# A change to a kernel

A Trainium2 kernel in raw Bass. Each change is traced through the code before it is run; then its result is given, and at the end why.

## The inputs

From the reference program:

~~~python
kernel_name = 'mk_rec_standalone_d1_rec_r8_6f8892'
~~~

The reference program's inputs, by name, type and shape:

~~~text
r_num_feat1: float32 [2048]
r_num_feat2: float32 [2048]
r_score: float32 [2048]
r_user_id: int32 [2048]
r_cand_item_id: int32 [2048]
r_cand_item_cat: int32 [2048]
r_exp_item_id: int32 [2048, 200]
r_exp_item_cat: int32 [2048, 200]
r_ipv_item_id: int32 [2048, 200]
r_ipv_item_cat: int32 [2048, 200]
L0_rec_emb_item_id: float32 [12500, 64]
L0_rec_emb_item_cat: float32 [1000, 32]
L0_rec_emb_user: float32 [12500, 32]
L0_rec_att_w1: float32 [384, 96]
L0_rec_att_b1: float32 [96]
L0_rec_att_w2: float32 [96, 1]
L0_rec_att_b2: float32 [1]
L0_rec_fc1_w: float32 [322, 200]
L0_rec_fc1_b: float32 [200]
L0_rec_bn1_g: float32 [200]
L0_rec_bn1_b: float32 [200]
L0_rec_bn1_m: float32 [200]
L0_rec_bn1_v: float32 [200]
L0_rec_fc2_w: float32 [200, 80]
L0_rec_fc2_b: float32 [80]
L0_rec_bn2_g: float32 [80]
L0_rec_bn2_b: float32 [80]
L0_rec_bn2_m: float32 [80]
L0_rec_bn2_v: float32 [80]
L0_rec_fc3_w: float32 [80, 1]
L0_rec_fc3_b: float32 [1]
~~~

## The kernel

This version passes the check below. Parts that the changes do not touch are left out, as marked.

~~~python
import concourse.bass as bass
from concourse import mybir
from contextlib import ExitStack
B, L = 2048, 200
D_ID, D_CAT, D_USER = 64, 32, 32
D = D_ID + D_CAT
H1, H2 = 200, 80
BN_EPS = 1e-5
P = 128
SEQS = 2
GB = 16
QUARTERS = P // (SEQS * GB)
LQ = L // QUARTERS
SQ = SEQS * QUARTERS
GROUPS = B // GB
ROW = SEQS * L
TB = 4
BATCHES = [(a, min(TB, LQ - a)) for a in range(0, LQ, TB)]
NB = len(BATCHES)
LC = 10
NC = LQ // LC
PARTS = 3
TBLOCK = 2
# ... lines 24 to 38 stand in the diff
NT = 512
def build(nc, feat1, feat2, score, user_id, cand_id, cand_cat, seq_id, seq_cat,
          emb_id, emb_cat, emb_user, att_w1, att_b1, att_w2, att_b2,
          fc1_w, fc1_b, bn1_g, bn1_b, bn1_m, bn1_v, fc2_w, fc2_b, bn2_g, bn2_b, bn2_m, bn2_v,
          fc3_w, fc3_b, out):
    f32, i32 = mybir.dt.float32, mybir.dt.int32
    ALU, ACT, AX = mybir.AluOpType, mybir.ActivationFunctionType, mybir.AxisListType.X
    bf16, f16 = mybir.dt.bfloat16, mybir.dt.float16
# ... lines 47 to 55 stand in the diff
            return ctx.enter_context(nc.sbuf_tensor(name, shape, dt))
        def pb(name, shape):
            return ctx.enter_context(nc.psum_tensor(name, shape, f32))
        def sem(name):
            return ctx.enter_context(nc.semaphore(name))
# ... lines 61 to 67 stand in the diff
        w2 = sb("w2", [D, 1])
        w2_cols = sb("w2_cols", [D, GB // COLS, P // COLS])
        b2 = sb("b2", [P, 1])
        idx_small = sb("idx_small", [P, 3, CH], i32)
        idx_neg = sb("idx_neg", [P, 3, CH])
        idx_wrapped = sb("idx_wrapped", [P, 3, CH])
# ... lines 74 to 97 stand in the diff
        seq_area = sb("seq_area", [P, GB * SQ * LQ])
        seqT = seq_area[0:D, :].rearrange("d (b q l) -> d b q l", b=GB, q=SQ)
        w_row = sb("w_row", [D, GB, D])
        hid = sb("hid", [D, HB, ROW])
        neg_max = sb("neg_max", [P, SEQS])
        exp_sum = sb("exp_sum", [P, SEQS])
# ... lines 104 to 110 stand in the diff
        def behind_seq(lanes, width):
            used[0] += width
            assert used[0] <= GB * SQ * LQ
            return seq_area[0:lanes, used[0] - width:used[0]]
# ... lines 115 to 126 left out
        score_s = sb("score_s", [P, CH])
        fin = sb("fin", [P, 8, CH])
        tp = [pb(f"tp{u}", [P, TB, P]) for u in range(2)]
        hp = [pb(f"hp{u}", [P, 512]) for u in range(2)]
# ... lines 131 to 145 stand in the diff
        table_ready = sem("table_ready")
        cat_spread = [sem(f"cat_spread{u}") for u in range(2)]
        onehot_ready = sem("onehot_ready")
        cat_put = sem("cat_put")
        cat_taken = sem("cat_taken")
# ... lines 151 to 156 stand in the diff
        setup_step = sem("setup_step")
        att_ready = sem("att_ready")
# ... lines 159 to 162 left out
        idx_loaded = [sem(f"idx_loaded{u}") for u in range(2)]
        idx_step = sem("idx_step")
        idx_ready = sem("idx_ready")
        gathered = [[sem(f"gathered{u}_{j}") for j in range(NB)] for u in range(2)]
        tp_put = sem("tp_put")
        tp_taken = sem("tp_taken")
        w_row_ready = sem("w_row_ready")
        hid_put = sem("hid_put")
# ... lines 171 to 178 left out
        lane_w_ready = sem("lane_w_ready")
        chunk_weighted = sem("chunk_weighted")
        chunk_pooled = sem("chunk_pooled")
# ... lines 182 to 196 left out
        block = ctx.enter_context(nc.Block())
        def groups(eng, body):
            for g in range(PEEL):
                body(g, g % 2, g // 2)
            with eng.Fori(PEEL // 2, GROUPS // 2) as t:
                body(2 * t, 0, t)
                body(2 * t + 1, 1, t)
            body(GROUPS, 0, GROUPS // 2)
        @block.sync
        def _(sp):
            def col(v):
                return v.rearrange("(n a) -> n a", a=1)
            sp.dma_start(idx_small[:, 0, :], cand_id.rearrange("(p c) -> p c", c=CH)).then_inc(small_loaded, 16)
# ... lines 210 to 240 stand in the diff
            sp.dma_start(fc3_s[:, :], fc3_w).then_inc(mlp_loaded, 16)
            sp.dma_start(fc3_bias[:, :], fc3_b.rearrange("(a n) -> a n", a=1).to_broadcast([P, 1])).then_inc(mlp_loaded, 16)
            sp.dma_start(score_s[:, :], score.rearrange("(p c) -> p c", c=CH)).then_inc(mlp_loaded, 16)
            for n, v in enumerate((fc1_b, bn1_g, bn1_b, bn1_m, bn1_v)):
                for c in range(2):
# ... lines 246 to 264 stand in the diff
            sp.dma_start(fc1_s[D_USER:D_USER + 2, :], fc1_w[0:2, :]).then_inc(late_loaded, 16)
            sp.dma_start(fc1_s[0:D_USER, :], fc1_w[2:2 + D_USER, :]).then_inc(late_loaded, 16)
            sp.dma_start(fc1_x[:, :, :], fc1_w[2 + D_USER:, :].rearrange("(a p) n -> p a n", p=D)).then_inc(late_loaded, 16)
            sp.dma_start(fc2_s[:, :, :], fc2_w.rearrange("(a p) n -> p a n", p=H1C)).then_inc(late_loaded, 16)
            sp.wait_ge(fin_step, 6)
# ... lines 270 to 274 left out
        def _(pool):
            def gather(dst, table, at):
                return pool.indirect_dma_start(out=dst, out_offset=None, in_=table,
                                               in_offset=bass.IndirectOffsetOnAxis(ap=at, axis=0))
            pool.memset(ident[:, :], 0.0).then_inc(consts_made, 1)
            pool.memset(shift[:, :], 0.0).then_inc(consts_made, 1)
            pool.wait_ge(consts_made, 1)
# ... lines 282 to 294 stand in the diff
                if isinstance(g, int) and g == 1:
                    pool.wait_ge(candT_put, CH // TB)
# ... lines 297 to 302 stand in the diff
                    if chunks > need and not (isinstance(g, int) and g < 2):
# ... lines 304 to 318 stand in the diff
                    pe.wait_ge(candT_taken, k - 1)
                for i in range(TB):
                    last = nc.tensor.transpose(tp[k % 2][0:D, i, :], cand_rows[:, c + i, :], ident[:, :])
                last.then_inc(candT_put, 1)
            pe.wait_ge(att_ready, 1)
# ... lines 324 to 330 left out
            def add_logits(b, k):
                pe.wait_ge(hid_ready, GB * b + COLS * (k + 1))
                if k == 0 and not (isinstance(b, int) and b == 0):
                    pe.wait_ge(logit_ready, b)
                for c in range(COLS):
                    m = P // COLS
                    last = nc.tensor.matmul(lp[c * m:(c + 1) * m, 0:ROW], w2_cols[:, k, :], hid[:, (COLS * k + c) % HB, :],
                                            start=(k == 0), stop=(k == GB // COLS - 1))
                last.then_inc(logit_add, 1)
            def body(g, u, t):
                first = isinstance(g, int) and g == 0
                second = isinstance(g, int) and g == 1
                last_one = isinstance(g, int) and g == GROUPS
                b = g - 1
                if not first:
                    pe.wait_ge(w_row_ready, b + 1)
                    pe.wait_ge(tp_taken, NB * (b + 1))
# ... lines 348 to 355 left out
                def look_up(j):
# ... lines 357 to 361 left out
                    for i in range(n):
                        at = (a + i - OBLOCKS[m][0][0]) * P
                        for c in range(CC):
                            last = nc.tensor.matmul(cp[(u + j) % 2][:, i * PARTS * D_CAT:(i + 1) * PARTS * D_CAT],
# ... lines 366 to 368 left out
                    last.then_inc(cat_put, 1)
                def spread_weights():
# ... lines 371 to 376 stand in the diff
                        last = nc.tensor.matmul(sp_w, shift[:, P - GB * (q + 1):2 * P - GB * (q + 1)],
# ... lines 378 to 385 stand in the diff
                if not last_one:
                    look_up(0)
                if not first:
                    add_logits(b, GB // COLS - 1)
                if not last_one:
# ... lines 391 to 401 stand in the diff
                        tile = tp[(u + j) % 2]
                        pe.wait_ge(gathered[u][j], 16 * n * (t + 1))
                        pe.wait_ge(cat_taken, k + 1)
                        if not (isinstance(g, int) and g == 0 and j < 2):
                            pe.wait_ge(tp_taken, k - 1)
                        for i in range(n):
# ... lines 408 to 413 stand in the diff
                        else:
                            pe.wait_ge(tp_taken, NB * GROUPS)
# ... lines 416 to 423 stand in the diff
            pe.wait_ge(user_taken, CH // TB)
            pe.wait_ge(poolT_ready, GROUPS)
            for k in range(B // NT):
# ... lines 427 to 439 left out
                for c in range(2):
                    last = nc.tensor.matmul(lp[0:H2, :], fc2_s[:, c, :], h1T[:, c, :], start=(c == 0), stop=(c == 1))
                last.then_inc(h2_put, 1)
            pe.wait_ge(h2_ready, B // NT)
            for c in range(CH):
                last = nc.tensor.matmul(sp_m[:, c:c + 1], h2T[:, c::CH], fc3_s[:, :], start=True, stop=True)
# ... lines 446 to 458 stand in the diff
                               bias=b1[:, :]).then_inc(tgt_taken, 1)
            act.wait_ge(tgt_taken, B // NT)
            def body(g, u, t):
                first = isinstance(g, int) and g == 0
                last_one = isinstance(g, int) and g == GROUPS
                b = g - 1
                if not first:
# ... lines 466 to 477 left out
                    for s in range(SEQS):
                        act.activation(prob[:, s, :], prob[:, s, :], ACT.Exp, bias=neg_max[:, s:s + 1],
                                       accum_out=exp_sum[:, s:s + 1]).then_inc(exp_ready, 1)
                def norm_weights():
                    act.wait_ge(inv_ready, b + 1)
                    for s in range(SEQS):
                        last = act.activation(prob[:, s, :], prob[:, s, :], ACT.Copy, scale=inv_sum[:, s:s + 1])
                    last.then_inc(prob_ready, 1)
                def lane_weights():
                    act.wait_ge(spread_put, b + 1)
# ... lines 488 to 493 stand in the diff
                                   ACT.Copy).then_inc(poolT_ready, 1)
                if not last_one:
                    for j, (a, n) in enumerate(BATCHES):
# ... lines 497 to 505 stand in the diff
                        act.wait_ge(tp_put, NB * g + j + 1)
                        if j == 0 and not first:
                            act.wait_ge(hid_put, GB * g)
# ... lines 509 to 521 stand in the diff
            act.activation(bn1_w[:, 1, :], bn1_w[:, 0, :], ACT.Sqrt).then_inc(bn_sqrt, 1)
# ... lines 523 to 537 left out
        def _(dve):
# ... lines 539 to 545 left out
            for n, size in enumerate(sizes):
                last = nc.vector.tensor_scalar(idx_neg[:, n, :], idx_small[:, n, :], 0.0, float(size), ALU.is_lt, ALU.mult)
            link(last)
            link(nc.vector.tensor_tensor(idx_wrapped[:, :, :], idx_small[:, :, :], idx_neg[:, :, :], ALU.add))
# ... lines 550 to 576 stand in the diff
            link(nc.vector.tensor_copy(cat_parts[:, :, 1, :], cat_left[0]))
            link(nc.vector.tensor_tensor(cat_left[1], cat_left[0], cat_parts[:, :, 1, :], ALU.subtract))
            dve.wait_ge(rows_numbered, 1)
# ... lines 580 to 598 stand in the diff
                first = isinstance(g, int) and g == 0
# ... lines 600 to 605 stand in the diff
                    k = NO * g + m
                    if m >= OB:
                        dve.wait_ge(cat_put, NB * g + TBLOCK * (m - OB + 1))
                    elif not first:
                        dve.wait_ge(cat_put, NB * g)
                    lo = OBLOCKS[m][0][0] * P
                    w = sum(n for _, n in OBLOCKS[m]) * P
                    for c in range(halves[0] * CC // 2, (halves[-1] + 1) * CC // 2):
                        last = nc.vector.tensor_scalar(onehot[m % OB][:, c, 0:w], cat_of[u][:, lo:lo + w],
# ... lines 615 to 617 left out
                def take_cat(j):
                    a, n = BATCHES[j]
                    dve.wait_ge(cat_put, NB * g + j + 1)
                    nc.vector.tensor_reduce(rows[u][:, a:a + n, D_ID:D],
                                            cp[(u + j) % 2][:, 0:n * PARTS * D_CAT].rearrange(
                                                "p (l k d) -> p l d k", k=PARTS, d=D_CAT), AX, ALU.add).then_inc(cat_taken, 1)
# ... lines 624 to 645 stand in the diff
                def behind(j):
# ... lines 647 to 654 stand in the diff
                            make_onehot(kind, (n,))
                def finish_pooling(b):
                    dve.wait_ge(chunk_pooled, NC * (b + 1))
# ... lines 658 to 675 left out
                if not first:
                    dve.wait_ge(logit_ready, b + 1)
                    nc.vector.tensor_reduce(neg_max[:, :], prob[:, :, :], AX, ALU.max, negate=True).then_inc(max_ready, 1)
# ... lines 679 to 681 left out
                if not first:
# ... lines 683 to 689 stand in the diff
                        behind(j)
                else:
                    for c in range(NC):
                        weight_chunk(b, v, c)
                        add_chunk(b, c)
                    finish_pooling(b)
            for g in range(PEEL):
                body(g, g % 2, g // 2)
            with dve.Fori(PEEL // 2, GROUPS // 2 - 1) as t:
                body(2 * t, 0, t)
                body(2 * t + 1, 1, t)
            body(GROUPS - 2, 0, GROUPS // 2 - 1)
            body(GROUPS - 1, 1, GROUPS // 2 - 1)
            body(GROUPS, 0, GROUPS // 2)
            dve.wait_ge(mlp_loaded, MLP_LOADS)
            for src, w in ((bn1, bn1_w), (bn2, bn2_w)):
                last = nc.vector.tensor_scalar(w[:, 0, :], src[:, 4, :], BN_EPS, None, ALU.add)
            last.then_inc(bn_step, 1)
# ... lines 708 to 727 left out
def kernel(**inputs):
# ... lines 729 to 731 left out
    def lanes(exp, ipv):
        x = np.stack([np.asarray(exp), np.asarray(ipv)]).reshape(SEQS, GROUPS, GB, QUARTERS, LQ)
        return x.transpose(1, 0, 3, 2, 4).reshape(GROUPS * P, LQ)
# ... lines 735 to 742 stand in the diff
        given[n] = inputs["L0_rec_" + n]
    arrays, args = {}, []
    for n, a in given.items():
# ... lines 746 to 752 left out
~~~

## The check

Each version is built for the chip and then run in the instruction-level simulator with its race detector on. The run must end, and the outputs must be finite and agree with the reference within bounds. A version can fail by a data race, a semaphore race, a deadlock, NaN or inf, wrong values, a read of memory that it has not written, or a refusal by the build. The simulator fills memory that was never written with NaN and refuses most reads of bytes that still belong to an earlier tile. The race detector takes semaphore waits and drains, with what follows from them, as order. Queue order serves between TensorE's matmuls and transposes, except in the row-tile case below; on another engine it does not order a compute instruction's write after an earlier compute instruction's read, whatever the distance. It also counts as data races, when nothing orders them, two engines on one PSUM bank and 32-partition quadrant, reads included; two matmuls from different row tiles of one tiling mode into one bank and quadrant; and two Pool instructions in which different Q7 cores both read or both write the same 16 partitions, the cores being counted from each operand's start partition. A wait on an engine's compute instruction covers its earlier compute instructions. Most reads of SBUF or PSUM bytes last written under another tensor's name are refused, padding included.

## Change 1, to the kernel above

~~~diff
--- before.py
+++ after.py
@@ -24,15 +24,21 @@
 OB = 3
 OBLOCKS = [BATCHES[m:m + TBLOCK] for m in range(0, NB, TBLOCK)]
 NO = len(OBLOCKS)
-BEHIND = {1: [(3, 0)], 2: [(3, 1)], 3: [(4, 0), ("p", 0)], 4: [(4, 1), ("p", 1)], 5: [(5, 0), ("w", 0)],
-          6: [(5, 1), ("a", 0)], 7: [(6, 0), ("w", 1)], 8: [(6, 1), ("a", 1)], 9: [("w", 2), ("p", 2)],
-          10: [("a", 2)], 11: [("p", 3)]}
+BEHIND = {1: [(3, 0)], 2: [(3, 1)], 3: [(4, 0), ("p", 0)], 4: [(4, 1), ("p", 1)], 5: [(5, 0), ("s", (0, 1))],
+          6: [(5, 1), ("s", (2, 3))], 7: [(6, 0), ("s", (4, 5)), ("a", 0)], 8: [("c", 0), (6, 1), ("s", (6, 7))],
+          9: [("p", 2), ("s", (8, 9)), ("a", 1)], 10: [("s", (10, 11, 12))], 11: [("p", 3), ("s", (13, 14)), ("a", 2)],
+          12: [("s", (15, 16))]}
+PREPARE = 5
+WEIGHT_AFTER = {5: 0, 7: 1, 9: 2}
+KEY = 1024
+WB = 2
+ROUNDS = -(-LQ // 8)
+SORT_STEPS = 4 + 2 * ROUNDS - 1
 TAIL = 3
 COLS = 4
 HB = 8
 PEEL = 4
 AHEAD = 2
-PIECES = 8
 CH = B // P
 EARLY = 3
 H1C = H1 // 2
@@ -47,9 +53,8 @@
     N_ID, N_CAT, N_USER = emb_id.shape[0], emb_cat.shape[0], emb_user.shape[0]
     CC = -(-N_CAT // P)
     FULL = N_CAT // P
-    assert N_CAT <= 2048
-    PW = B * SQ * LQ // (PIECES * P)
-    cat_fixed = nc.dram_tensor("cat_fixed", (GROUPS, LQ * P), f16, kind="Internal").ap()
+    assert N_CAT <= KEY <= 2048 and N_ID * KEY < 1 << 24
+    cat_turned = nc.dram_tensor("cat_turned", (GROUPS, LQ * P), f16, kind="Internal").ap()
     ctx = ExitStack()
     with ctx:
         def sb(name, shape, dt=f32):
@@ -61,7 +66,7 @@
         ident = sb("ident", [P, P])
         shift = sb("shift", [P, 2 * P - GB])
         gather_lanes = sb("gather_lanes", [P, SEQS * GB])
-        w1_abcd = sb("w1_abcd", [D, 4, D])
+        w_prod = sb("w_prod", [D, D])
         w_seq = sb("w_seq", [D, D])
         w_tgt = sb("w_tgt", [D, D])
         b1 = sb("b1", [D, 1])
@@ -74,24 +79,29 @@
         idx_fixed = sb("idx_fixed", [P, 3, CH], i32)
         candT = sb("candT", [D, B])
         tgtT = sb("tgtT", [D, B])
-        user_rows = sb("user_rows", [P, CH, D_USER])
-        late = sb("late", [P, SEQS * B])
-        poolT = late[0:D, :].rearrange("d (s b) -> d s b", s=SEQS)
-        assert 5 * PW <= SEQS * B
-        cat_raw = [late[:, n * PW:(n + 1) * PW].bitcast(i32) for n in range(2)]
-        cat_neg = late[:, 2 * PW:3 * PW]
-        cat_wrapped = late[:, 3 * PW:4 * PW]
-        cat_ok = [late[:, 4 * PW + n * PW // 2:4 * PW + (n + 1) * PW // 2].bitcast(f16) for n in range(2)]
+        poolT = sb("poolT", [D, SEQS, B])
         table_row = sb("table_row", [P, CC])
         table_row_i = sb("table_row_i", [P, CC], i32)
         cat_parts = sb("cat_parts", [P, CC, PARTS, D_CAT], bf16)
         cat_of = [sb(f"cat_of{u}", [P, LQ * P], f16) for u in range(2)]
         onehot = [sb(f"onehot{n}", [P, CC, TBLOCK * TB * P], bf16) for n in range(OB)]
-        idx_raw = [sb(f"idx_raw{u}", [P, LQ], i32) for u in range(2)]
-        grp_neg = sb("grp_neg", [P, LQ])
-        grp_wrapped = sb("grp_wrapped", [P, LQ])
+        idx_raw = [sb(f"idx_raw{u}", [P, 2, LQ], i32) for u in range(2)]
+        grp_neg = sb("grp_neg", [P, 2, LQ])
+        grp_wrapped = sb("grp_wrapped", [P, 2, LQ])
+        grp_ok = grp_neg
+        keys = [sb("keys0", [P, LQ]), grp_wrapped[:, 0, :]]
+        sorted_keys = sb("sorted_keys", [P, ROUNDS * 8])
+        key_i = sb("key_i", [P, LQ], i32)
+        key_hi = sb("key_hi", [P, LQ], i32)
+        is_other = grp_neg[:, 1, :]
+        cat_lane = sb("cat_lane", [P, LQ])
+        cat16 = sb("cat16", [LQ, P], f16)
+        others = sb("others", [P, 1])
+        steps_needed = [sb(f"steps_needed{u}", [1, 1], i32) for u in range(2)]
+        last_item = sb("last_item", [P, D_ID])
         idx = [sb(f"idx{u}", [P, LQ], i32) for u in range(2)]
         rows = [sb(f"rows{u}", [P, LQ, D]) for u in range(2)]
+        user_rows = rows[0][:, 0:CH, 0:D_USER]
         cand_rows = rows[1][:, 0:CH, :]
         cat_table = rows[1][:, 2 * CH:2 * CH + CC, 0:D_CAT]
         cat_left = [rows[1][:, 2 * CH:2 * CH + CC, (1 + n) * D_CAT:(2 + n) * D_CAT] for n in range(2)]
@@ -104,7 +114,8 @@
         inv_sum = sb("inv_sum", [P, SEQS])
         prob = sb("prob", [P, SEQS, L])
         lane_w = sb("lane_w", [P, LQ])
-        weighted = sb("weighted", [P, LC, D])
+        weighted = [sb(f"weighted{n}", [P, LC, D]) for n in range(WB)]
+        w1_abc = weighted[1][0:D, 0:3, :]
         partial = sb("partial", [P, NC, D])
         pooled = sb("pooled", [P, D])
         used = [0]
@@ -131,15 +142,20 @@
         lp = pb("lp", [P, 512])
         cp = [pb(f"cp{u}", [P, 512]) for u in range(2)]
         misc = pb("misc", [P, 512])
+        turned, lane_counts = misc[0:LQ, P:2 * P], misc[0:1, 2 * P:3 * P]
         sp_w, sp_p, sp_m = misc[:, 0:LQ], misc[0:D, 64:64 + SEQS * GB], misc[:, 96:96 + CH]
         consts_made = sem("consts_made")
         att_loaded = sem("att_loaded")
         mlp_loaded = sem("mlp_loaded")
         small_loaded = sem("small_loaded")
-        cat_raw_loaded = [sem(f"cat_raw_loaded{n}") for n in range(2)]
-        cat_step = sem("cat_step")
-        cat_piece_ready = sem("cat_piece_ready")
-        cat_stored = [sem(f"cat_stored{n}") for n in range(PIECES)]
+        sort_step = sem("sort_step")
+        sorted_ready = sem("sorted_ready")
+        cat_lane_ready = sem("cat_lane_ready")
+        turned_put = sem("turned_put")
+        cat16_ready = sem("cat16_ready")
+        cat_stored = sem("cat_stored")
+        count_ready = sem("count_ready")
+        last_item_loaded = sem("last_item_loaded")
         table_loaded = sem("table_loaded")
         table_cleared = sem("table_cleared")
         rows_numbered = sem("rows_numbered")
@@ -151,6 +167,7 @@
         shift_ready = sem("shift_ready")
         small_fixed = sem("small_fixed")
         small_gathered = sem("small_gathered")
+        user_gathered = sem("user_gathered")
         late_loaded = sem("late_loaded")
         user_put = sem("user_put")
         user_taken = sem("user_taken")
@@ -210,31 +227,27 @@
             sp.dma_start(idx_small[:, 1, :], cand_cat.rearrange("(p c) -> p c", c=CH)).then_inc(small_loaded, 16)
             sp.dma_start(idx_small[:, 2, :], user_id.rearrange("(p c) -> p c", c=CH)).then_inc(small_loaded, 16)
             def load_idx(g, u):
-                sp.dma_start(idx_raw[u][:, :], seq_id[bass.ds(g * P, P), :]).then_inc(idx_loaded[u], 16)
+                sp.dma_start(idx_raw[u][:, 0, :], seq_id[bass.ds(g * P, P), :]).then_inc(idx_loaded[u], 16)
+                sp.dma_start(idx_raw[u][:, 1, :], seq_cat[bass.ds(g * P, P), :]).then_inc(idx_loaded[u], 16)
             def spread_cat(g, u):
-                sp.dma_start(cat_of[u][:, :], cat_fixed[bass.ds(g, 1), :].to_broadcast([P, LQ * P])).then_inc(cat_spread[u], 16)
-            def load_piece(n):
-                if n >= 2:
-                    sp.wait_ge(cat_piece_ready, n - 1)
-                sp.dma_start(cat_raw[n % 2], seq_cat[n * P:(n + 1) * P, :]).then_inc(cat_raw_loaded[n % 2], 16)
-            def store_piece(n):
-                sp.wait_ge(cat_piece_ready, n + 1)
-                k = GROUPS // PIECES
-                sp.dma_start(cat_fixed[n * k:(n + 1) * k, :].rearrange("g (r c) -> (g r) c", c=PW),
-                             cat_ok[n % 2]).then_inc(cat_stored[n], 16)
-            load_piece(0)
+                sp.wait_ge(cat16_ready, g + 1)
+                sp.nop(nofuse=True)
+                sp.dma_start(cat_turned[bass.ds(g, 1), :].rearrange("a (l p) -> (a l) p", p=P), cat16[:, :]).then_inc(cat_stored, 16)
+                sp.wait_ge(cat_stored, 16 * (g + 1))
+                sp.nop(nofuse=True)
+                if not (isinstance(g, int) and g < 2):
+                    sp.wait_ge(onehot_ready, NO * (g - 1))
+                    sp.nop(nofuse=True)
+                sp.dma_start(cat_of[u][:, :], cat_turned[bass.ds(g, 1), :].to_broadcast([P, LQ * P])).then_inc(cat_spread[u], 16)
             load_idx(0, 0)
-            load_piece(1)
             load_idx(1, 1)
             sp.wait_ge(table_cleared, 1)
             sp.dma_start(cat_table[:, 0:FULL, :], emb_cat[0:FULL * P, :].rearrange("(c p) d -> p c d", p=P)).then_inc(table_loaded, 16)
             if N_CAT > FULL * P:
                 sp.dma_start(cat_table[0:N_CAT - FULL * P, FULL, :], emb_cat[FULL * P:, :]).then_inc(table_loaded, 16)
-            store_piece(0)
-            sp.wait_ge(cat_stored[0], 16)
-            spread_cat(0, 0)
-            spread_cat(1, 1)
-            sp.dma_start(w1_abcd[:, :, :], att_w1.rearrange("(a p) n -> p a n", p=D)).then_inc(att_loaded, 16)
+            sp.dma_start(last_item[:, :], emb_id[N_ID - 1:N_ID, :].to_broadcast([P, D_ID])).then_inc(last_item_loaded, 16)
+            sp.dma_start(w1_abc, att_w1[0:3 * D, :].rearrange("(a p) n -> p a n", p=D)).then_inc(att_loaded, 16)
+            sp.dma_start(w_prod[:, :], att_w1[3 * D:, :]).then_inc(att_loaded, 16)
             sp.dma_start(b1[:, :], col(att_b1)).then_inc(att_loaded, 16)
             sp.dma_start(w2[:, :], att_w2).then_inc(att_loaded, 16)
             sp.dma_start(b2[:, :], att_b2.rearrange("(a n) -> a n", a=1).to_broadcast([P, 1])).then_inc(att_loaded, 16)
@@ -246,19 +259,19 @@
                     sp.dma_start(bn1[:, n, c:c + 1], col(v)[c * H1C:(c + 1) * H1C, :]).then_inc(mlp_loaded, 16)
             for n, v in enumerate((fc2_b, bn2_g, bn2_b, bn2_m, bn2_v)):
                 sp.dma_start(bn2[:, n, :], col(v)).then_inc(mlp_loaded, 16)
-            for n in range(2, PIECES):
-                load_piece(n)
-                store_piece(n - 1)
-            store_piece(PIECES - 1)
-            for n in range(1, PIECES):
-                sp.wait_ge(cat_stored[n], 16)
-            with sp.Fori(1, GROUPS // 2) as t:
+            def feed(g, u, more=True):
+                if more:
+                    sp.wait_ge(sorted_ready, g + 1)
+                    sp.nop(nofuse=True)
+                    load_idx(g + 2, u)
+                spread_cat(g, u)
+            for g in range(2):
+                feed(g, g)
+            with sp.Fori(1, GROUPS // 2 - 1) as t:
                 for u in range(2):
-                    g = 2 * t + u
-                    sp.wait_ge(idx_ready, g - 1)
-                    load_idx(g, u)
-                    sp.wait_ge(onehot_ready, NO * (g - 1))
-                    spread_cat(g, u)
+                    feed(2 * t + u, u)
+            for g in range(GROUPS - 2, GROUPS):
+                feed(g, g % 2, more=False)
             sp.wait_ge(hid_put, GB * GROUPS)
             sp.dma_start(smallT[D_USER:D_USER + 1, :], feat1.rearrange("(a n) -> a n", a=1)).then_inc(late_loaded, 16)
             sp.dma_start(smallT[D_USER + 1:D_USER + 2, :], feat2.rearrange("(a n) -> a n", a=1)).then_inc(late_loaded, 16)
@@ -282,13 +295,17 @@
             pool.affine_select(out=ident[:, :], in_=ident[:, :], compare_op=ALU.not_equal, fill=1.0, base=0,
                                pattern=[[-1, P]], channel_multiplier=1).then_inc(consts_made, 1)
             pool.iota(table_row_i[:, :], pattern=[[P, CC]], base=0, channel_multiplier=1).then_inc(rows_numbered, 1)
+            pool.wait_ge(last_item_loaded, 16)
             pool.wait_ge(small_fixed, 1)
             for c in range(CH):
                 gather(cand_rows[:, c, 0:D_ID], emb_id, idx_fixed[:, 0, c:c + 1]).then_inc(small_gathered, 16)
                 gather(cand_rows[:, c, D_ID:D], emb_cat, idx_fixed[:, 1, c:c + 1]).then_inc(small_gathered, 16)
-                gather(user_rows[:, c, :], emb_user, idx_fixed[:, 2, c:c + 1]).then_inc(small_gathered, 16)
             def body(g, u, t):
-                if isinstance(g, int) and g >= GROUPS:
+                if isinstance(g, int) and g == GROUPS:
+                    pool.wait_ge(chunk_pooled, NC * (g - 1))
+                    pool.nop(nofuse=True)
+                    for c in range(CH):
+                        gather(user_rows[:, c, :], emb_user, idx_fixed[:, 2, c:c + 1]).then_inc(user_gathered, 16)
                     return
                 pool.wait_ge(idx_ready, g + 1)
                 pool.nop(nofuse=True)
@@ -297,6 +314,9 @@
                     pool.nop(nofuse=True)
                     pool.wait_ge(table_ready, 1)
                     pool.nop(nofuse=True)
+                pool.wait_ge(count_ready, g + 1)
+                pool.nop(nofuse=True)
+                needed = pool.value_load(steps_needed[u][0:1, 0:1])
                 need = 0
                 for j, (a, n) in enumerate(BATCHES):
                     chunks = (a + n + LC - 1) // LC
@@ -304,15 +324,25 @@
                         pool.wait_ge(chunk_pooled, NC * (g - 2) + chunks)
                         pool.nop(nofuse=True)
                         need = chunks
-                    for l in range(a, a + n):
-                        gather(rows[u][:, l, 0:D_ID], emb_id, idx[u][:, l:l + 1]).then_inc(gathered[u][j], 16)
+                    with pool.If(needed > a):
+                        for l in range(a, a + n):
+                            gather(rows[u][:, l, 0:D_ID], emb_id, idx[u][:, l:l + 1]).then_inc(gathered[u][j], 16)
+                    with pool.Else():
+                        pool.tensor_copy(rows[u][:, a:a + n, 0:D_ID],
+                                         last_item[:, :].unsqueeze(1).to_broadcast([P, n, D_ID])).then_inc(gathered[u][j], 16 * n)
             groups(pool, body)
         @block.tensor
         def _(pe):
             pe.wait_ge(table_ready, 1)
             pe.wait_ge(shift_ready, 1)
             pe.wait_ge(consts_made, 3)
-            pe.wait_ge(small_gathered, 16 * 3 * CH)
+            def turn_indices(n):
+                pe.wait_ge(cat_lane_ready, n + 1)
+                pe.nop(nofuse=True)
+                nc.tensor.transpose(turned, cat_lane[:, :], ident[:, :])
+                nc.tensor.transpose(lane_counts, others[:, :], ident[:, :]).then_inc(turned_put, 1)
+            turn_indices(0)
+            pe.wait_ge(small_gathered, 16 * 2 * CH)
             for c in range(0, CH, TB):
                 k = c // TB
                 if k >= 2:
@@ -371,6 +401,9 @@
                     pe.wait_ge(prob_ready, b + 1)
                     if not second:
                         pe.wait_ge(poolT_ready, g - 1)
+                    else:
+                        pe.wait_ge(cat16_ready, 2)
+                        pe.wait_ge(count_ready, 2)
                     if not (isinstance(b, int) and b == 0):
                         pe.wait_ge(lane_w_ready, b)
                     for q in range(SQ):
@@ -378,8 +411,11 @@
                                                 prob[:, q // QUARTERS, (q % QUARTERS) * LQ:(q % QUARTERS + 1) * LQ],
                                                 start=(q == 0), stop=(q == SQ - 1))
                     last.then_inc(spread_put, 1)
-                def gather_pooled(b):
+                def gather_pooled(b, after_turn=True):
                     pe.wait_ge(pooled_ready, b + 1)
+                    if after_turn:
+                        pe.wait_ge(cat16_ready, b + 3)
+                        pe.wait_ge(count_ready, b + 3)
                     if not (isinstance(b, int) and b == 0):
                         pe.wait_ge(poolT_ready, b)
                     nc.tensor.matmul(sp_p, pooled[:, :], gather_lanes[:, :], start=True, stop=True).then_inc(pool_put, 1)
@@ -391,11 +427,18 @@
                     for j in range(1, AHEAD):
                         look_up(j)
                 if not first and not second:
-                    gather_pooled(g - 2)
+                    gather_pooled(g - 2, after_turn=not last_one)
                 if not last_one:
                     for j, (a, n) in enumerate(BATCHES):
                         if j == EARLY and not first:
                             spread_weights()
+                        if j == PREPARE and not (isinstance(g, int) and g == GROUPS - 1):
+                            if first:
+                                pe.wait_ge(cat16_ready, 1)
+                                pe.wait_ge(count_ready, 1)
+                            else:
+                                pe.wait_ge(lane_w_ready, g)
+                            turn_indices(g + 1)
                         if j + AHEAD < NB:
                             look_up(j + AHEAD)
                         k = NB * g + j
@@ -408,6 +451,8 @@
                             last = nc.tensor.transpose(tile[0:D, i, :], rows[u][:, a + i, :], ident[:, :])
                         last.then_inc(tp_put, 1)
                 else:
+                    spread_weights()
+                    pe.wait_ge(user_gathered, 16 * CH)
                     for k in range(CH // TB):
                         if k >= 2:
                             pe.wait_ge(user_taken, k - 1)
@@ -416,8 +461,7 @@
                         for i in range(TB):
                             last = nc.tensor.transpose(tp[k % 2][0:D_USER, i, :], user_rows[:, k * TB + i, :], ident[:, :])
                         last.then_inc(user_put, 1)
-                    spread_weights()
-                    gather_pooled(b)
+                    gather_pooled(b, after_turn=False)
             groups(pe, body)
             pe.wait_ge(mlp_loaded, MLP_LOADS)
             pe.wait_ge(late_loaded, LATE_LOADS)
@@ -446,13 +490,19 @@
             last.then_inc(y_put, 1)
         @block.scalar
         def _(act):
+            def keep_cats(n):
+                act.wait_ge(turned_put, n + 1)
+                if not (isinstance(n, int) and n == 0):
+                    act.wait_ge(cat_stored, 16 * n)
+                act.activation(cat16[:, :], turned, ACT.Copy).then_inc(cat16_ready, 1)
+            keep_cats(0)
             def take_small(k, dst, w, put, taken):
                 act.wait_ge(put, k + 1)
                 act.activation(dst.rearrange("d (p c) -> d c p", c=CH)[:, k * TB:(k + 1) * TB, :],
                                tp[k % 2][0:w, :, :], ACT.Copy).then_inc(taken, 1)
             for k in range(CH // TB):
                 take_small(k, candT[:, :], D, candT_put, candT_taken)
-            act.wait_ge(att_loaded, 64)
+            act.wait_ge(att_loaded, 80)
             for k in range(B // NT):
                 act.wait_ge(tgt_put, k + 1)
                 act.activation(tgtT[:, k * NT:(k + 1) * NT], hp[k % 2][0:D, :], ACT.Identity,
@@ -488,6 +538,16 @@
                     if not (isinstance(b, int) and b == 0):
                         act.wait_ge(pooled_ready, b)
                     act.activation(lane_w[:, :], sp_w, ACT.Copy).then_inc(lane_w_ready, 1)
+                def weight(b, v, c):
+                    act.wait_ge(lane_w_ready, b + 1)
+                    if c >= WB:
+                        act.wait_ge(chunk_pooled, NC * b + c - WB + 1)
+                    elif not (isinstance(b, int) and b == 0):
+                        act.wait_ge(chunk_pooled, NC * b)
+                    for l in range(LC):
+                        last = act.activation(weighted[c % WB][:, l, :], rows[v][:, c * LC + l, :], ACT.Copy,
+                                              scale=lane_w[:, c * LC + l:c * LC + l + 1])
+                    last.then_inc(chunk_weighted, 1)
                 def keep_pooled(b):
                     act.wait_ge(pool_put, b + 1)
                     act.activation(poolT[:, :, bass.ds(b * GB, GB)], sp_p.rearrange("d (s b) -> d s b", s=SEQS),
@@ -497,9 +557,6 @@
                         if j == 1 and not first:
                             norm_weights()
                         if j == 2 and not (isinstance(g, int) and g < 2):
-                            if isinstance(g, int) and g == 2:
-                                for k in range(PIECES):
-                                    act.wait_ge(cat_stored[k], 16)
                             keep_pooled(g - 2)
                         if j == EARLY and not first:
                             lane_weights()
@@ -509,13 +566,17 @@
                         act.activation(seqT[:, :, :, a:a + n].rearrange("d b q l -> d q b l"),
                                        tp[(u + j) % 2][0:D, 0:n, :].rearrange("d l (q b) -> d q b l", q=SQ),
                                        ACT.Copy).then_inc(tp_taken, 1)
+                        if j == PREPARE and not (isinstance(g, int) and g == GROUPS - 1):
+                            keep_cats(g + 1)
+                        if j in WEIGHT_AFTER and not first:
+                            weight(b, 1 - u, WEIGHT_AFTER[j])
                 else:
                     norm_weights()
                     keep_pooled(g - 2)
+                    lane_weights()
                     act.wait_ge(hid_put, GB * GROUPS)
                     for k in range(CH // TB):
                         take_small(k, smallT[0:D_USER, :], D_USER, user_put, user_taken)
-                    lane_weights()
                     keep_pooled(b)
             groups(act, body)
             act.wait_ge(bn_step, 1)
@@ -550,27 +611,63 @@
             for n, size in enumerate(sizes):
                 last = nc.vector.tensor_scalar(idx_fixed[:, n, :], idx_wrapped[:, n, :], 0.0, float(size - 1), ALU.max, ALU.min)
             last.then_inc(small_fixed, 1)
-            def fix_idx(g, u):
-                dve.wait_ge(idx_loaded[u], 8 * (g - u) + 16)
-                nc.vector.tensor_scalar(grp_neg[:, :], idx_raw[u][:, :], 0.0, float(N_ID), ALU.is_lt, ALU.mult).then_inc(idx_step, 1)
-                dve.wait_ge(idx_step, 2 * g + 1)
-                nc.vector.tensor_tensor(grp_wrapped[:, :], idx_raw[u][:, :], grp_neg[:, :], ALU.add).then_inc(idx_step, 1)
-                dve.wait_ge(idx_step, 2 * g + 2)
-                if not (isinstance(g, int) and g < 2):
-                    dve.wait_ge(tp_put, NB * (g - 1))
-                nc.vector.tensor_scalar(idx[u][:, :], grp_wrapped[:, :], 0.0, float(N_ID - 1), ALU.max, ALU.min).then_inc(idx_ready, 1)
-            fix_idx(0, 0)
-            def fix_piece(n):
-                dve.wait_ge(cat_raw_loaded[n % 2], 16 * (n // 2 + 1))
-                nc.vector.tensor_scalar(cat_neg, cat_raw[n % 2], 0.0, float(N_CAT), ALU.is_lt, ALU.mult).then_inc(cat_step, 1)
-                dve.wait_ge(cat_step, 2 * n + 1)
-                nc.vector.tensor_tensor(cat_wrapped, cat_raw[n % 2], cat_neg, ALU.add).then_inc(cat_step, 1)
-                dve.wait_ge(cat_step, 2 * n + 2)
-                if n >= 2:
-                    dve.wait_ge(cat_stored[n - 2], 16)
-                nc.vector.tensor_scalar(cat_ok[n % 2], cat_wrapped, 0.0, float(N_CAT - 1), ALU.max, ALU.min).then_inc(cat_piece_ready, 1)
+            def sort_step_of(n, u, k):
+                V = nc.vector
+                if k == 0:
+                    dve.wait_ge(idx_loaded[u], 16 * (n - u) + 32)
+                    if not (isinstance(n, int) and n == 0):
+                        dve.wait_ge(idx_ready, n)
+                    for c, size in enumerate((N_ID, N_CAT)):
+                        last = V.tensor_scalar(grp_neg[:, c, :], idx_raw[u][:, c, :], 0.0, float(size), ALU.is_lt, ALU.mult)
+                    last.then_inc(sort_step, 1)
+                    return
+                dve.wait_ge(sort_step, (SORT_STEPS - 1) * n + k)
+                if k >= 4:
+                    dve.nop(nofuse=True)
+                if k == 1:
+                    V.tensor_tensor(grp_wrapped[:, :, :], idx_raw[u][:, :, :], grp_neg[:, :, :], ALU.add).then_inc(sort_step, 1)
+                elif k == 2:
+                    for c, size in enumerate((N_ID, N_CAT)):
+                        last = V.tensor_scalar(grp_ok[:, c, :], grp_wrapped[:, c, :], 0.0, float(size - 1), ALU.max, ALU.min)
+                    last.then_inc(sort_step, 1)
+                elif k == 3:
+                    V.scalar_tensor_tensor(out=keys[0][:, :], in0=grp_ok[:, 0, :], scalar=float(-KEY),
+                                           in1=grp_ok[:, 1, :], op0=ALU.mult, op1=ALU.add).then_inc(sort_step, 1)
+                elif k % 2 == 0:
+                    r = (k - 4) // 2
+                    V.max(sorted_keys[:, 8 * r:8 * r + 8], keys[r % 2][:, :]).then_inc(
+                        sorted_ready if r == ROUNDS - 1 else sort_step, 1)
+                else:
+                    r = (k - 5) // 2
+                    V.match_replace(keys[(r + 1) % 2][:, :], sorted_keys[:, 8 * r:8 * r + 8], keys[r % 2][:, :],
+                                    float(-KEY * N_ID)).then_inc(sort_step, 1)
+            def decode(n, u):
+                V = nc.vector
+                top_key = float((N_ID - 1) * KEY)
+                dve.wait_ge(sorted_ready, n + 1)
+                if not (isinstance(n, int) and n == 0):
+                    dve.wait_ge(turned_put, n)
+                V.tensor_scalar(key_i[:, :], sorted_keys[:, 0:LQ], top_key, None, ALU.add).then_inc(idx_step, 1)
+                V.tensor_scalar(is_other[:, :], sorted_keys[:, 0:LQ], KEY - top_key, 0.0, ALU.is_ge, ALU.add,
+                                accum_out=others[:, :])
+                dve.wait_ge(idx_step, 2 * n + 1)
+                V.tensor_scalar(key_hi[:, :], key_i[:, :], KEY.bit_length() - 1, None, ALU.logical_shift_right).then_inc(idx_step, 1)
+                dve.wait_ge(idx_step, 2 * n + 2)
+                V.scalar_tensor_tensor(out=cat_lane[:, :], in0=key_hi[:, :], scalar=float(-KEY), in1=key_i[:, :],
+                                       op0=ALU.mult, op1=ALU.add).then_inc(cat_lane_ready, 1)
+                if not (isinstance(n, int) and n < 2):
+                    dve.wait_ge(tp_put, NB * (n - 1))
+                V.tensor_scalar(idx[u][:, :], key_hi[:, :], -1.0, float(N_ID - 1), ALU.mult, ALU.add).then_inc(idx_ready, 1)
+            def count_steps(n, u):
+                dve.wait_ge(turned_put, n + 1)
+                nc.vector.tensor_reduce(steps_needed[u][:, :], lane_counts, AX, ALU.max).then_inc(count_ready, 1)
+            for k in range(SORT_STEPS):
+                sort_step_of(0, 0, k)
+            decode(0, 0)
+            for k in range(SORT_STEPS):
+                sort_step_of(1, 1, k)
+            count_steps(0, 0)
             nc.vector.memset(cat_table[:, :, :], 0.0).then_inc(table_cleared, 1)
-            fix_piece(0)
             dve.wait_ge(table_loaded, 16 * (1 + (N_CAT > FULL * P)))
             link(nc.vector.tensor_copy(cat_parts[:, :, 0, :], cat_table[:, :, :]))
             link(nc.vector.tensor_tensor(cat_left[0], cat_table[:, :, :], cat_parts[:, :, 0, :], ALU.subtract))
@@ -580,19 +677,17 @@
             nc.vector.tensor_copy(table_row[:, :], table_row_i[:, :])
             nc.vector.tensor_copy(cat_parts[:, :, 2, :], cat_left[1]).then_inc(table_ready, 1)
             dve.wait_ge(table_ready, 1)
-            for n in range(1, PIECES):
-                fix_piece(n)
-            dve.wait_ge(att_loaded, 64)
+            dve.wait_ge(att_loaded, 80)
             link(nc.vector.memset(w2_cols[:, :, :], 0.0))
             nc.vector.tensor_copy(w2_cols[:, :, :].rearrange("d a b -> d (a b)")[:, 0::P // COLS + 1],
                                   w2[:, :].to_broadcast([D, GB // COLS]))
-            nc.vector.tensor_tensor(w_seq[:, :], w1_abcd[:, 0, :], w1_abcd[:, 2, :], ALU.add)
+            nc.vector.tensor_tensor(w_seq[:, :], w1_abc[:, 0, :], w1_abc[:, 2, :], ALU.add)
             dve.wait_ge(consts_made, 3)
             nc.vector.tensor_reduce(gather_lanes[:, :].rearrange("p (s b) -> p s b", s=SEQS),
                                     ident[:, :].rearrange("p (s q b) -> p s b q", s=SEQS, q=QUARTERS), AX, ALU.add)
             nc.vector.tensor_copy(shift[:, P - GB:P].rearrange("p (k c) -> p k c", c=COLS),
                                   ident[:, :].rearrange("p (c k) -> p k c", c=COLS)[:, 0:GB // COLS, :]).then_inc(shift_ready, 1)
-            nc.vector.tensor_tensor(w_tgt[:, :], w1_abcd[:, 1, :], w1_abcd[:, 2, :], ALU.subtract).then_inc(att_ready, 1)
+            nc.vector.tensor_tensor(w_tgt[:, :], w1_abc[:, 1, :], w1_abc[:, 2, :], ALU.subtract).then_inc(att_ready, 1)
             dve.wait_ge(att_ready, 1)
             dve.wait_ge(candT_taken, CH // TB)
             def body(g, u, t):
@@ -600,6 +695,7 @@
                 last_one = isinstance(g, int) and g == GROUPS
                 b = g - 1
                 v = 1 - u
+                more_to_sort = not (isinstance(g, int) and g >= GROUPS - 2)
                 def make_onehot(m, halves=(0, 1)):
                     if m == 0:
                         dve.wait_ge(cat_spread[u], 16 * (t + 1))
@@ -624,22 +720,24 @@
                 def weight_chunk(b, v, c):
                     if c == 0:
                         dve.wait_ge(lane_w_ready, b + 1)
-                    if not (isinstance(b, int) and b == 0 and c == 0):
-                        dve.wait_ge(chunk_pooled, NC * b + c)
+                    if c >= WB:
+                        dve.wait_ge(chunk_pooled, NC * b + c - WB + 1)
+                    elif not (isinstance(b, int) and b == 0):
+                        dve.wait_ge(chunk_pooled, NC * b)
                     ls = slice(c * LC, (c + 1) * LC)
-                    nc.vector.tensor_tensor(weighted[:, :, :], rows[v][:, ls, :],
+                    nc.vector.tensor_tensor(weighted[c % WB][:, :, :], rows[v][:, ls, :],
                                             lane_w[:, ls].unsqueeze(2).to_broadcast([P, LC, D]),
                                             ALU.mult).then_inc(chunk_weighted, 1)
                 def add_chunk(b, c):
                     dve.wait_ge(chunk_weighted, NC * b + c + 1)
-                    nc.vector.tensor_reduce(partial[:, c, :], weighted[:, :, :].rearrange("p l d -> p d l"), AX,
+                    nc.vector.tensor_reduce(partial[:, c, :], weighted[c % WB][:, :, :].rearrange("p l d -> p d l"), AX,
                                             ALU.add).then_inc(chunk_pooled, 1)
                 def make_right_sides(quarter):
                     if quarter == 0 and not first:
                         dve.wait_ge(hid_put, GB * g)
                     for i in range(quarter * GB // 4, (quarter + 1) * GB // 4):
                         last = nc.vector.scalar_tensor_tensor(
-                            out=w_row[:, i, :], in0=w1_abcd[:, 3, :], scalar=candT[:, bass.ds(g * GB + i, 1)],
+                            out=w_row[:, i, :], in0=w_prod[:, :], scalar=candT[:, bass.ds(g * GB + i, 1)],
                             in1=w_seq[:, :], op0=ALU.mult, op1=ALU.add)
                     if quarter == 3:
                         last.then_inc(w_row_ready, 1)
@@ -647,8 +745,11 @@
                     for kind, n in BEHIND.get(j, []):
                         if kind == "p":
                             make_right_sides(n)
-                        elif kind == "w" and not first:
-                            weight_chunk(b, v, n)
+                        elif kind == "s" and more_to_sort:
+                            for k in n:
+                                sort_step_of(g + 2, u, k)
+                        elif kind == "c" and not (isinstance(g, int) and g == GROUPS - 1):
+                            count_steps(g + 1, v)
                         elif kind == "a" and not first:
                             add_chunk(b, n)
                         elif isinstance(kind, int):
@@ -683,7 +784,7 @@
                     dve.wait_ge(exp_ready, SEQS * (b + 1))
                     nc.vector.reciprocal(inv_sum[:, :], exp_sum[:, :]).then_inc(inv_ready, 1)
                 if not last_one and not (isinstance(g, int) and g == GROUPS - 1):
-                    fix_idx(g + 1, v)
+                    decode(g + 1, v)
                 if not last_one:
                     for j in range(AHEAD + 1, NB):
                         take_cat(j)
@@ -735,8 +836,7 @@
     nc = bacc.Bacc("TRN2", target_bir_lowering=False, num_devices=1)
     given = {n: inputs[n] for n in ("r_num_feat1", "r_num_feat2", "r_score", "r_user_id", "r_cand_item_id", "r_cand_item_cat")}
     given["seq_item_id"] = lanes(inputs["r_exp_item_id"], inputs["r_ipv_item_id"])
-    cats = lanes(inputs["r_exp_item_cat"], inputs["r_ipv_item_cat"]).reshape(GROUPS, P, LQ).transpose(0, 2, 1)
-    given["seq_item_cat"] = cats.reshape(PIECES * P, -1)
+    given["seq_item_cat"] = lanes(inputs["r_exp_item_cat"], inputs["r_ipv_item_cat"])
     for n in ("emb_item_id", "emb_item_cat", "emb_user", "att_w1", "att_b1", "att_w2", "att_b2",
               "fc1_w", "fc1_b", "bn1_g", "bn1_b", "bn1_m", "bn1_v",
               "fc2_w", "fc2_b", "bn2_g", "bn2_b", "bn2_m", "bn2_v", "fc3_w", "fc3_b"):
~~~

### Trace

1. The diff in order.
- Constants: BEHIND gets "s" and "c" entries; PREPARE, WEIGHT_AFTER, KEY, WB, ROUNDS and SORT_STEPS are new; PIECES goes.
- DRAM: `cat_fixed` becomes `cat_turned`, written per group.
- SBUF: `w_prod`, two-plane `idx_raw`/`grp_neg`/`grp_wrapped`, `keys`, `sorted_keys`, `key_i`, `key_hi`, `cat_lane`, `cat16`, `others`, `steps_needed`, `last_item`. `user_rows` moves into `rows[0]`, `w1_abc` into `weighted[1]`, and `poolT` stands alone.
- PSUM: `turned` and `lane_counts` are added in bank `misc`.
- Semaphores: the sort, turn and count semaphores, `cat_stored`, `last_item_loaded`, `user_gathered`.
- SP: `load_idx` loads two planes; `spread_cat` stores and spreads; `feed` replaces the pieces.
- Pool: user gathers move to g = 128; If/Else stands around the gathers.
- PE: `turn_indices`, at the start and at j = 5; extra waits on `misc`.
- ACT: `keep_cats`, and `weight` for chunks 0 to 2; `att_loaded` goes to 80.
- DVE: `sort_step_of`, `decode` and `count_steps` replace `fix_idx` and `fix_piece`.
- Host: categories are laid out like ids.

2. Constants. LQ = 50, NB = 13, NO = 7, NC = 5, GROUPS = 128, CH = 16. ROUNDS = 7 and SORT_STEPS = 4 + 14 - 1 = 17. Steps k = 0 to 15 increment `sort_step`, 16 per group; k = 16 has r = 6 and increments `sorted_ready`. Step k waits for 16n + k, which matches. BEHIND lists steps 0 to 16 once each, in order.

3. Does the key arithmetic hold? The key is -1024*id + cat, exact under the assert on 2^24. Adding (N_ID-1)*1024 gives (N_ID-1-id)*1024 + cat, nonnegative. A shift by 10 gives N_ID-1-id, and both id and category come back. The replacement -1024*N_ID is below every real key, and 7 rounds of 8 give 56 >= 50 sorted entries. Keys descend, so the last item's entries come last, and `others` counts the rest. Softmax pooling does not depend on sequence order, and each id keeps its category. The arithmetic closes.

4. Are the sort buffers reused too early? `grp_neg[:, 1, :]` is `is_other` in `decode(n)`. The next k = 0 waits `idx_ready` for n, whose increment is on a later DVE instruction, so it covers that write and the reads of `sorted_keys`. `keys[1]` is `grp_wrapped[:, 0, :]`, rewritten at k = 1 only after that. Closed by `dve.wait_ge(idx_ready, n)`.

5. `idx_loaded`: two loads of 16 per group. Group n needs 32*((n-u)/2) + 32 = 16*(n-u) + 32, as coded. Reloading `idx_raw[u]` waits `sorted_ready` g+1, after its readers. This count agrees.

6. `w1_abc` shares `weighted[1]`. DMA writes it, `att_loaded` reaches 5*16 = 80 after w1_abc, w_prod, b1, w2 and b2, and DVE reads it before `att_ready`. ACT's first overwrite is chunk 1 of b = 0, behind `lane_w_ready`, which descends from group 0's logits and hence from `att_ready`. Ordered.

7. `user_rows` in `rows[0]`: Pool waits `chunk_pooled` 5*127 = 635, covering group 126, the last user of `rows[0]`. PE waits `user_gathered` 256 = 16*CH. That closes.

8. Start-up, PE. Its stream begins `pe.wait_ge(table_ready, 1)`, `pe.wait_ge(shift_ready, 1)`, `pe.wait_ge(consts_made, 3)`. Only then comes `turn_indices(0)`, whose second transpose carries `.then_inc(turned_put, 1)`. No printed line on any other engine increments `turned_put`.

9. Start-up, DVE. After `small_fixed` it runs sort steps 0 to 16 for group 0, then `decode(0, 0)`, which for n = 0 skips `dve.wait_ge(turned_put, n)`. It runs the 17 steps for group 1; `idx_loaded[1]` reaches 32 from the unconditional `load_idx(1, 1)`, and `idx_ready` is 1. So far nothing stops. Next is `count_steps(0, 0)`, whose first line is `dve.wait_ge(turned_put, n + 1)`, that is, `turned_put >= 1`.

10. Can `turned_put` reach 1 there? PE first needs `table_ready` at 1. The increment is on `nc.vector.tensor_copy(cat_parts[:, :, 2, :], cat_left[1]).then_inc(table_ready, 1)`, a DVE instruction later than `count_steps(0, 0)`. Even `table_cleared`, which lets SP load `cat_table`, is incremented by the memset after `count_steps(0, 0)`. `shift_ready` is also incremented later on DVE. The wait on DVE's in-order stream therefore precedes the increments of `table_ready` and `shift_ready` that PE needs: DVE waits for PE's `turned_put`, PE waits for DVE's `table_ready`. The semaphores stay at `turned_put` = 0 and `table_ready` = 0.

11. Could another engine break the cycle? SP stands at `sp.wait_ge(table_cleared, 1)`. Pool waits `last_item_loaded`, a load SP issues after that point. ACT stands in `keep_cats(0)` at `act.wait_ge(turned_put, 1)`. None of them increments `table_ready` in a printed line. The cycle stands on every schedule.

12. Bank `misc`, as a second place. `keep_cats(n)` on ACT reads `misc[0:50, ...]` and `count_steps(n)` on DVE reads `misc[0:1, ...]`, same bank and quadrant 0. The Trainium skill's PSUM page says that two engines reading one bank and quadrant together collide. For n = 0 both wait only on `turned_put` 1, with no printed order between them. Neither read is reached, because `turned_put` never rises.

13. Before the block, is anything racing? DVE's sort steps are chained by `sort_step`, and the SP loads go to separate buffers with separate semaphores. The assert on N_ID is not evaluated here, and the full SBUF total cannot be formed from the printed lines; net growth is a few KiB per partition.

14. Weighing: the start-up cycle between DVE at `count_steps(0, 0)` and PE at `table_ready` is certain and comes before the possible `misc` collision. The forecast is a hang.

Verdict before the run: it deadlocks (chance of passing: 3 in 100).

### Result

The version deadlocked.

~~~text
DeadlockException: Deadlock detected!
simulate(): machine quiescent with 16 timeline(s) still parked — deadlock:
  core 0 I-1774: parked on SemWait { wait: SyncWait { sync_type: semaphore, id: 115, ant_name: Some("table_ready"), wait_mode: sem_ge_imm, wait_value: Some(1), wait_reg: None }, receive_overhead_ns: 12 }
  core 0 I-211: parked on SemWait { wait: SyncWait { sync_type: semaphore, id: 111, ant_name: Some("last_item_loaded"), wait_mode: sem_ge_imm, wait_value: Some(16), wait_reg: None }, receive_overhead_ns: 8 }
  core 0 I-5624: parked on SemWait { wait: SyncWait { sync_type: semaphore, id: 107, ant_name: Some("turned_put"), wait_mode: sem_ge_imm, wait_value: Some(1), wait_reg: None }, receive_overhead_ns: 8 }
  core 0 I-60: parked on SemWait { wait: SyncWait { sync_type: semaphore, id: 113, ant_name: Some("table_cleared"), wait_mode: sem_ge_imm, wait_value: Some(1), wait_reg: None }, receive_overhead_ns: 0 }
  core 0 I-6836: parked on SemWait { wait: SyncWait { sync_type: semaphore, id: 107, ant_name: Some("turned_put"), wait_mode: sem_ge_imm, wait_value: Some(1), wait_reg: None }, receive_overhead_ns: 7 }
[cut]
~~~

## Trying a fix

Steps 9 to 11 found it: `table_ready` (1), `turned_put` (1), `table_cleared` (1) and `last_item_loaded` (16) are parked; the message is cut. With PE's opening waits left as they are, `count_steps(0, 0)` must follow `shift_ready`. Also mended: step 12's `misc` reads, and `groups`, whose symbolic g = 127 asks for `cat_lane_ready` 129 of 128.

~~~diff
--- before.py
+++ after.py
@@ -216,7 +216,9 @@
             for g in range(PEEL):
                 body(g, g % 2, g // 2)
-            with eng.Fori(PEEL // 2, GROUPS // 2) as t:
+            with eng.Fori(PEEL // 2, GROUPS // 2 - 1) as t:
                 body(2 * t, 0, t)
                 body(2 * t + 1, 1, t)
+            body(GROUPS - 2, 0, GROUPS // 2 - 1)
+            body(GROUPS - 1, 1, GROUPS // 2 - 1)
             body(GROUPS, 0, GROUPS // 2)
         @block.sync
@@ -660,5 +662,5 @@
                 V.tensor_scalar(idx[u][:, :], key_hi[:, :], -1.0, float(N_ID - 1), ALU.mult, ALU.add).then_inc(idx_ready, 1)
             def count_steps(n, u):
-                dve.wait_ge(turned_put, n + 1)
+                dve.wait_ge(cat16_ready, n + 1)
                 nc.vector.tensor_reduce(steps_needed[u][:, :], lane_counts, AX, ALU.max).then_inc(count_ready, 1)
             for k in range(SORT_STEPS):
@@ -667,5 +669,4 @@
             for k in range(SORT_STEPS):
                 sort_step_of(1, 1, k)
-            count_steps(0, 0)
             nc.vector.memset(cat_table[:, :, :], 0.0).then_inc(table_cleared, 1)
             dve.wait_ge(table_loaded, 16 * (1 + (N_CAT > FULL * P)))
@@ -690,4 +691,5 @@
             nc.vector.tensor_tensor(w_tgt[:, :], w1_abc[:, 1, :], w1_abc[:, 2, :], ALU.subtract).then_inc(att_ready, 1)
             dve.wait_ge(att_ready, 1)
+            count_steps(0, 0)
             dve.wait_ge(candT_taken, CH // TB)
             def body(g, u, t):
~~~

DVE now raises `table_ready` and `shift_ready` before the first count, so PE can turn group 0. Waiting for `cat16_ready` puts DVE's read of `misc` behind ACT's and still implies `turned_put`. Peeling groups 126 and 127 lets PE and ACT skip the turn of a group 128. The new wait closes no printed cycle, since SP's store needs no count. Left-out pooling lines, the Pool branch and ACT's shared `chunk_weighted` remain the risk; a pass is more likely than not. Chance of passing: 77 in 100.

The patched version stopped with an error in the simulator.

~~~text
RuntimeError: Attempt to update semaphore #156 gathered1_5 but it's being used by a software dma
~~~

### A second try, on top of the first

The start-up fault is gone: the run gets past group 0's count into Pool's branches, and a fault that the deadlock hid now shows. The message names `gathered1_5`, so u = 1 and j = 5, and refuses an update because a software DMA uses that semaphore. In the `If` arm `gather(...)` raises `gathered[u][j]` by 16 through Pool's DMA path; in the `Else` arm `pool.tensor_copy(...)`, a compute instruction, raises the same one by `16 * n`. Change 1 added that arm. Every j has the slip. A repair that leaves PE's wait as it is must keep `16 * n` per batch from either arm, because PE waits for `16 * n * (t + 1)`. A second semaphore would leave PE without a fixed count, so the fill becomes n plain Pool DMAs from `last_item`, 16 each; the table gather stays skipped.

~~~diff
--- before.py
+++ after.py
@@ -331,6 +331,6 @@
                             gather(rows[u][:, l, 0:D_ID], emb_id, idx[u][:, l:l + 1]).then_inc(gathered[u][j], 16)
                     with pool.Else():
-                        pool.tensor_copy(rows[u][:, a:a + n, 0:D_ID],
-                                         last_item[:, :].unsqueeze(1).to_broadcast([P, n, D_ID])).then_inc(gathered[u][j], 16 * n)
+                        for l in range(a, a + n):
+                            pool.dma_start(rows[u][:, l, 0:D_ID], last_item[:, :]).then_inc(gathered[u][j], 16)
             groups(pool, body)
         @block.tensor
~~~

Both arms now raise `gathered[u][j]` only by software DMAs, n times 16, so PE's count holds. The source is loaded before Pool's `last_item_loaded` wait ends, and the `chunk_pooled` wait still orders each write of a reused `rows` buffer after its readers. The new risk is a plain copy and an indirect gather sharing one semaphore, and faults in later groups or the last one that no run has reached. A pass is likelier than not. Chance of passing: 77 in 100.

The patched version passed the check.

The pass confirms that with every `gathered` increment coming from a software DMA the run ends with right values; the patched version was not run on a chip. The patch cures the refusal. It gives up Pool's one copy per spared batch for n DMAs, so Pool issues n software DMAs in either arm, as many as before the change, though the table gathers stay skipped. Another place to mend is the copy's semaphore: raise a new one and let PE choose its wait by `steps_needed`. Of the first try's hunks, the `misc` wait and the peeling in `groups` were not tested alone.

## Why change 1 failed

The deciding rule for the deadlock comes from the code: DVE's wait and PE's wait each stand, in their own stream, ahead of the increment that the other needs. Before the change `fix_idx` and `fix_piece` awaited nothing from PE during start-up, so DVE always reached `table_ready`. A chip would hang too; the Trainium skill's page on debugging hangs lists an unsatisfiable set of semaphore waits as a cause.

The rule for the second fault comes from the simulator's message: a semaphore that a software DMA is using takes no update from a compute instruction. The Trainium skill's DMA page likewise advises a dedicated semaphore for DMA. Before the change Pool raised `gathered[u][j]` by gathers alone, with no branch. What a chip does with the mixed semaphore was not tried.

By the code there was a third: the guard `isinstance(g, int) and g == GROUPS - 1` is never true inside a `Fori`, whose g is symbolic, and `groups` ran group 127 there.

The trace in hindsight. The forecast of a hang was right, and steps 8 to 10 decided it.

Step 13 is false where it says SP loads go "to separate buffers with separate semaphores": `load_idx` sends two loads into planes of one `idx_raw[u]` on one `idx_loaded[u]`, 2 × 16 = 32, and five loads share `att_loaded`, 80. Both are awaited at full count, so no fault follows.

Step 12's collision in `misc` between ACT and DVE was never run. In the patched version `count_steps` waits for `cat16_ready`, which follows ACT's read. Step 13 left the `N_ID` assert and the SBUF total open; the simulator ran, so the build accepted both.

The trace named Pool's If/Else in step 1 but did not weigh the compute increment on `gathered[u][j]`, which stopped the next run. It also did not check the new guards on group 127 against the loop in `groups`.

To carry over. When a change inserts a wait on another engine's result into a start-up sequence, list what that engine awaits before producing it, directly or through other engines, and check whether any of those increments stands after the new wait in the waiting engine's own stream. When a branch replaces a DMA by a compute instruction, check also what kind of increment its semaphore takes.
